# Transformer block with rotary causal attention and a spiking feed-forward branch

A Trainium2 kernel in Tile, and a series of changes to it. Each change is traced through the code, then its result is given.

The kernel normalizes `x` on VectorE and GpSimd, transposes it on TensorE into `xT`, and feeds an attention branch and a feed-forward branch from that one buffer. The q, k, v and feed-forward projections use fp16 high and low parts of both operands, three matmuls per product in `three`, summed in PSUM. Attention runs per group of four heads: `pieces_b` finds row maxima and stores them as extra rows of `qS`, `pieces_c` exponentiates scores and sums values into `pav`, and `pieces_d` applies the output projection, while `pieces_f` runs the feed-forward branch and its spike steps. Every piece gets a time, `events` is sorted by it, and the instructions after the setup are issued in that order, where a new piece may first finish an older one of its group. Semaphores and slots are then assigned automatically from the tiles each instruction reads and writes.

## The inputs

The reference program's inputs, by name, type and shape:

~~~text
L0_attn_x: float32 [16, 1024, 256]
L0_attn_Wq: float32 [256, 256]
L0_attn_bq: float32 [256]
L0_attn_Wk: float32 [256, 256]
L0_attn_bk: float32 [256]
L0_attn_Wv: float32 [256, 256]
L0_attn_bv: float32 [256]
L0_attn_Wo: float32 [256, 256]
L0_attn_bo: float32 [256]
L0_attn_token_positions: int32 [512]
L0_ffn_W_fc: float32 [1024, 256]
L0_ffn_W_proj: float32 [256, 1024]
~~~

## The kernel

This version passes the check below.

~~~python
from contextlib import ExitStack
import numpy as np
import concourse.bass as bass
import concourse.tile as tile
from concourse import mybir
from concourse.masks import make_identity
from concourse._compat import with_exitstack
F32 = mybir.dt.float32
F16 = mybir.dt.float16
BF16 = mybir.dt.bfloat16
AF = mybir.ActivationFunctionType
ALU = mybir.AluOpType
AX = mybir.AxisListType
PSUM = bass.MemoryType.PSUM
DRAM = bass.MemoryType.DRAM
P = 128
H = 16
DK = 16
HD = DK // 2
SLOT = 64
SR = 3 * DK
CR = SR + 2
KR = SR
VW = DK + 1
VT = 32
THETA = 10000.0
EPS = 1e-5
NEG = -float(2**60)
SHIFT = 64.0
WS = 256.0
SCALE = 0.25
BETA = 0.9
THRESHOLD = 1.0
NUM_STEPS = 5
LAG = 1.5
UNTIL = 0.55
@with_exitstack
def tile_block(ctx: ExitStack, tc, x, wqkv, bqk, bv, wo, bo, wfc, wproj, cos, sin, out):
    nc = tc.nc
    B, S, D = x.shape
    F = wfc.shape[1]
    KD = D // P
    KF = F // P
    NC = S // P
    QB = 512
    NQB = S // QB
    CPB = QB // P
    NG = H // 4
    GW = 4 * DK
    const = ctx.enter_context(tc.tile_pool(name="const", bufs=1))
    sb = ctx.enter_context(tc.tile_pool(name="sb", bufs=2))
    ps_s = ctx.enter_context(tc.tile_pool(name="ps_s", bufs=3, space=PSUM))
    ps_o = ctx.enter_context(tc.tile_pool(name="ps_o", bufs=1, space=PSUM))
    dram = ctx.enter_context(tc.tile_pool(name="dram", bufs=1, space=DRAM))
    def load_half(b, i):
        t = sb.tile([P, NC // 2, D], F32, tag="x", bufs=4, name=f"x_{b}_{i}")
        rows = x[b, i * S // 2 : (i + 1) * S // 2, :]
        nc.sync.dma_start(t, rows.rearrange("(c p) d -> p c d", p=P))
        return t
    def load_x(b):
        return [load_half(b, i) for i in range(2)]
    x_first = load_x(0)
    def split_weights(w, n, name):
        k = w.shape[0] // P
        hi = const.tile([P, k, n], F16, name=f"{name}_hi")
        lo = const.tile([P, k, n], F16, name=f"{name}_lo")
        t = sb.tile([P, k, n], F32, tag="qkhl", bufs=1, name=f"{name}_stage")
        nc.sync.dma_start(t, w.rearrange("(k p) n -> p k n", p=P))
        nc.scalar.mul(hi, t, WS)
        nc.vector.scalar_tensor_tensor(
            lo.rearrange("p k n -> p (k n)"), t.rearrange("p k n -> p (k n)"), WS,
            hi.rearrange("p k n -> p (k n)"), ALU.mult, ALU.subtract,
        )
        return hi, lo
    w_qkv = split_weights(wqkv, 3 * D, "wqkv")
    bqk_sb = const.tile([P, 4], F32, name="bqk_sb")
    nc.scalar.dma_start(bqk_sb, bqk)
    cos_sb = const.tile([P, 1, S], F32, name="cos_sb")
    nc.scalar.dma_start(cos_sb[:, 0, :], cos)
    sin_sb = const.tile([P, 1, S], F32, name="sin_sb")
    nc.scalar.dma_start(sin_sb[:, 0, :], sin)
    ident = const.tile([P, P], F32, name="ident")
    make_identity(nc, ident)
    ident16 = const.tile([P, P], F16, name="ident16")
    nc.vector.tensor_copy(ident16, ident)
    identb = const.tile([P, P], BF16, name="identb")
    nc.vector.tensor_copy(identb, ident)
    mask_qk = const.tile([P, P], BF16, name="mask_qk")
    nc.gpsimd.memset(mask_qk, 0.0)
    nc.gpsimd.affine_select(
        out=mask_qk, in_=mask_qk, compare_op=ALU.is_ge, fill=NEG, base=0,
        pattern=[[-1, P]], channel_multiplier=1,
    )
    neg_half = const.tile([P, NC], F32, name="neg_half")
    nc.gpsimd.memset(neg_half, -0.5)
    shift_rows = sb.tile([P, 2, S], F16, tag="ms", bufs=1, name="shift_rows")
    nc.gpsimd.memset(shift_rows, SHIFT)
    scr = []
    for i in range(2):
        pair = []
        for name in "qk":
            t = dram.tile([H, KR, S], F16, name=f"scr_{name}{i}")
            pair.append(t)
        nc.sync.dma_start(
            pair[1][:, 2 * DK :, :], shift_rows
        )
        scr.append(pair)
    w_fc = split_weights(wfc, F, "wfc")
    w_proj = split_weights(wproj, D, "wproj")
    wo_sb = const.tile([P, KD, D], F32, name="wo_sb")
    nc.scalar.dma_start(wo_sb, wo.rearrange("(k p) n -> p k n", p=P))
    bo_sb = const.tile([P, D], F32, name="bo_sb")
    nc.scalar.dma_start(bo_sb, bo.partition_broadcast(P))
    bv_sb = const.tile([P, KD, 1], F32, name="bv_sb")
    nc.scalar.dma_start(bv_sb, bv.rearrange("(k p o) -> p k o", p=P, o=1))
    bv_wide = sb.tile([P, KD, P], F32, tag="ms", bufs=1, name="bv_wide")
    nc.vector.tensor_copy(bv_wide, bv_sb.broadcast_to([P, KD, P]))
    pbo = ps_o.tile([P, D], F32, tag="o", name="pbo")
    for k in range(KD):
        nc.tensor.matmul(
            pbo, lhsT=bv_wide[:, k, :], rhs=wo_sb[:, k, :], start=(k == 0), stop=(k == KD - 1)
        )
    nc.vector.tensor_tensor(bo_sb, pbo, bo_sb, ALU.add)
    v_sb = []
    for i in range(2):
        t = const.tile([P, NC, H * VW + VT - VW], F32, name=f"v_sb{i}")
        nc.gpsimd.memset(t, 1.0)
        v_sb.append(t)
    class Batch:
        def __init__(self, b):
            self.b = b
            self.v = v_sb[b % 2]
            self.attn = [None] * NQB
    def three(out, lhs, rhs, first, last):
        for n, (i, j) in enumerate(((0, 0), (0, 1), (1, 0))):
            nc.tensor.matmul(
                out, lhsT=lhs[i], rhs=rhs[j], start=first and n == 0, stop=last and n == 2
            )
    def pieces_a(st):
        b = st.b
        st.mv, st.rstd = [None] * 2, [None] * 2
        st.qS, st.kS = [None] * NG, [None] * NG
        box = {}
        out_pieces = []
        def norm(i):
            if i == 0:
                st.xT = sb.tile([P, 2, KD, S], F16, tag="xT", name=f"xT_{b}")
            xt = st.x[i]
            n = NC // 2
            stats = sb.tile([P, n, 6], F32, tag="stats", name=f"stats_{b}_{i}")
            mv = sb.tile([P, n, 2], F32, tag="mv", name=f"mv_{b}_{i}")
            for c in range(n):
                nc.vector.bn_stats(stats[:, c, :], xt[:, c, :])
                nc.vector.bn_aggr(mv[:, c, :], stats[:, c, :])
            rstd = sb.tile([P, n], F32, tag="rstd", name=f"rstd_{b}_{i}")
            nc.vector.tensor_scalar(rstd, mv[:, :, 1], EPS, None, ALU.add)
            nc.gpsimd.tensor_tensor(rstd, rstd, neg_half[:, :n], ALU.pow)
            st.mv[i], st.rstd[i] = mv, rstd
        def normed(n):
            xn = sb.tile([P, 2, D], F32, tag="xn", bufs=1, name=f"xn_{b}_{n}")
            for j in range(2):
                i, cc = divmod(2 * n + j, NC // 2)
                nc.vector.tensor_scalar(
                    xn[:, j, :], st.x[i][:, cc, :], st.mv[i][:, cc, 0:1],
                    st.rstd[i][:, cc : cc + 1], ALU.subtract, ALU.mult,
                )
            hl = sb.tile([P, 2, 2, D], F16, tag="xhl", name=f"xhl_{b}_{n}")
            nc.scalar.copy(hl[:, 0], xn)
            nc.gpsimd.tensor_tensor(hl[:, 1], xn, hl[:, 0], ALU.subtract)
            box["xhl", n] = hl
        def turned(n):
            hl = box.pop(("xhl", n))
            pt = ps_o.tile([P, 2, KD, 2, P], F16, tag="o", name=f"pxT_{b}_{n}")
            for part in range(2):
                for k in range(KD):
                    for j in range(2):
                        nc.tensor.transpose(
                            pt[:, part, k, j, :], hl[:, part, j, k * P : (k + 1) * P], ident16
                        )
            nc.scalar.copy(
                st.xT[:, :, :, 2 * n * P : (2 * n + 2) * P].rearrange("p a k t -> p (a k) t"),
                pt.rearrange("p a k j t -> p (a k) (j t)"),
            )
        for n in range(NC // 2):
            stages = [lambda n=n: normed(n), None, lambda n=n: turned(n)]
            if n % (NC // 4) == 0:
                first = stages[0]
                stages = [lambda n=n: norm(n // (NC // 4)), first] + stages[1:]
            out_pieces.append((0.5, stages, "xn", 0))
        def qk(t, half, eo):
            key = t, half
            if eo == 0:
                box[key] = ps_s.tile([P, 2, QB], F32, tag="s", name=f"pqk_{b}_{t}_{half}")
                box["qk", t, half] = sb.tile(
                    [P, 2, QB], F32, tag="qk", name=f"qk_{b}_{t}_{half}"
                )
            pt = box[key]
            col = (2 * t + eo) * P
            cols = slice(half * QB, (half + 1) * QB)
            for k in range(KD):
                three(
                    pt[:, eo, :],
                    [w[:, k, col : col + P] for w in w_qkv],
                    [st.xT[:, part, k, cols] for part in range(2)],
                    k == 0, k == KD - 1,
                )
            nc.scalar.activation(
                box["qk", t, half][:, eo, :], pt[:, eo, :], AF.Identity,
                bias=bqk_sb[:, 2 * t + eo : 2 * t + eo + 1], scale=1.0 / WS,
            )
        def multiplied(t, half):
            r = box["qk", t, half]
            cols = slice(half * QB, (half + 1) * QB)
            ms = sb.tile([P, 2, QB], F32, tag="ms", bufs=1, name=f"ms_{b}_{t}_{half}")
            nc.gpsimd.tensor_tensor(ms, r, sin_sb[:, :, cols].broadcast_to([P, 2, QB]), ALU.mult)
            nc.gpsimd.tensor_tensor(r, r, cos_sb[:, :, cols].broadcast_to([P, 2, QB]), ALU.mult)
            box["ms"] = ms
        def added(t, half):
            r = box.pop(("qk", t, half))
            ms = box.pop("ms")
            nc.vector.tensor_tensor(r[:, 0, :], r[:, 0, :], ms[:, 1, :], ALU.subtract)
            nc.vector.tensor_tensor(r[:, 1, :], ms[:, 0, :], r[:, 1, :], ALU.add)
            box["r", t, half] = r
        def high(t, half):
            if half == 0:
                box["hl", t] = sb.tile([P, 2, 2, S], F16, tag="qkhl", bufs=1, name=f"qkhl_{b}_{t}")
            cols = slice(half * QB, (half + 1) * QB)
            nc.scalar.copy(box["hl", t][:, 0, :, cols], box["r", t, half])
        def low(t, half):
            cols = slice(half * QB, (half + 1) * QB)
            hl = box["hl", t]
            nc.vector.tensor_tensor(
                hl[:, 1, :, cols], box.pop(("r", t, half)), hl[:, 0, :, cols], ALU.subtract
            )
        def stored(t):
            hl = box.pop(("hl", t))
            to = scr[b % 2][t]
            for part in range(2):
                for eo in range(2):
                    at = part * DK + eo * HD
                    nc.sync.dma_start(to[:, at : at + HD, :], hl[:, part, eo, :])
        for t in range(2):
            for half in range(2):
                out_pieces.append((1.3, [lambda t=t, half=half: qk(t, half, 0)], "qk", 1))
                stages = [
                    lambda t=t, half=half: qk(t, half, 1),
                    lambda t=t, half=half: multiplied(t, half),
                    None,
                    lambda t=t, half=half: added(t, half),
                    lambda t=t, half=half: high(t, half),
                    lambda t=t, half=half: low(t, half),
                ]
                if half == 1:
                    stages += [lambda t=t: stored(t)]
                out_pieces.append((1.3, stages, "qk", 1))
        def values(n):
            pv = ps_s.tile([P, 2, QB], F32, tag="s", name=f"pv_{b}_{n}")
            for j in range(2):
                c = 2 * n + j
                for k in range(KD):
                    three(
                        pv[:, 0, j * D : (j + 1) * D],
                        [st.xT[:, part, k, c * P : (c + 1) * P] for part in range(2)],
                        [w[:, k, 2 * D : 3 * D] for w in w_qkv],
                        k == 0, k == KD - 1,
                    )
            nc.scalar.mul(
                st.v[:, 2 * n : 2 * n + 2, : H * VW].rearrange("p c (h w) -> p c h w", w=VW)[
                    :, :, :, :DK
                ],
                pv[:, 0, :].rearrange("p (c h d) -> p c h d", c=2, d=DK),
                1.0 / WS,
            )
        for n in range(NC // 2):
            out_pieces.append((1.3, [lambda n=n: values(n)]))
        return out_pieces
    def load_slots(st, g):
        for t, name, copies in (
            (0, "qS", ((0, 2 * DK, 0), (2 * DK, 3 * DK, 0))),
            (1, "kS", ((0, DK, 0), (DK, SLOT, 0))),
        ):
            rows = scr[st.b % 2][t].rearrange("(g h t) r s -> g t r h s", g=NG, t=2)
            tile_ = sb.tile([P, 2, S], F16, tag=name, bufs=4, name=f"{name}_{st.b}_{g}")
            getattr(st, name)[g] = tile_
            for two in range(2):
                for r0, r1, at in copies:
                    nc.sync.dma_start(
                        tile_[two * SLOT + r0 : two * SLOT + r1, :, :],
                        rows[g, two, at : at + r1 - r0],
                    )
    def pieces_b(st, g):
        unit = st.b * NG + g
        box = {}
        def scores(to, h, c, k0, k1, diagonal):
            two, hp = h % 2, h // 2
            r = slice(SLOT * two, SLOT * two + SR)
            nc.tensor.matmul(
                to,
                lhsT=st.qS[g][r, hp, c * P : (c + 1) * P],
                rhs=st.kS[g][r, hp, k0:k1],
                start=True, stop=not diagonal,
            )
            if diagonal:
                nc.tensor.matmul(
                    to[:, k1 - k0 - P :], lhsT=identb, rhs=mask_qk, start=False, stop=True
                )
        def near(c):
            if c == 0:
                box["nm"] = sb.tile([P, 2, 2, NC], F32, tag="nm", name=f"nm_{unit}")
            w = (c + 1) * P
            for i in range(2):
                t = ps_s.tile([P, 2, QB], F32, tag="s", name=f"pm_{unit}_{c}_{i}")
                for j in range(2):
                    scores(t[:, j, :w], 2 * i + j, c, 0, w, True)
                nc.vector.tensor_reduce(
                    box["nm"][:, :, i, c], t[:, :, :w], axis=AX.X, op=ALU.max, negate=True
                )
        def far(c, i):
            w = (c + 1) * P
            for j in range(2):
                t = ps_s.tile([P, 2 * QB], F32, tag="s", name=f"pm_{unit}_{c}_{i}_{j}")
                scores(t[:, :QB], 2 * i + j, c, 0, QB, False)
                scores(t[:, QB:w], 2 * i + j, c, QB, w, True)
                nc.vector.tensor_reduce(
                    box["nm"][:, j, i, c : c + 1], t[:, :w], axis=AX.X, op=ALU.max, negate=True
                )
        def halves():
            nm = box["nm"].rearrange("p t h c -> p t (h c)")
            hl = sb.tile([P, 2, 2, 2 * NC], F16, tag="nmhl", name=f"nmhl_{unit}")
            nc.vector.tensor_scalar(hl[:, :, 0, :], nm, 1.0 / SHIFT, None, ALU.mult)
            nc.vector.scalar_tensor_tensor(
                hl[:, :, 1, :], nm, 1.0 / SHIFT, hl[:, :, 0, :], ALU.mult, ALU.subtract
            )
            n = 8 * NC
            pt = ps_o.tile([n, P], F16, tag="o", name=f"pnm_{unit}")
            nc.tensor.transpose(pt, hl.rearrange("p t a c -> p (t a c)"), ident16)
            rows = sb.tile([n, P], F16, tag="rows", name=f"rows_{unit}")
            nc.vector.tensor_copy(rows, pt)
            for two in range(2):
                at = SLOT * two + SR
                nc.sync.dma_start(
                    st.qS[g][at : at + 2, :, :].rearrange(
                        "r h (c q) -> r (h c) q", q=P
                    ),
                    rows[two * n // 2 : (two + 1) * n // 2, :],
                )
        todo = [(2 * (c + 1) + 0.3, lambda c=c: near(c)) for c in range(CPB)]
        for c in range(CPB, NC):
            todo += [(c + 1 + 0.3, lambda c=c, i=i: far(c, i)) for i in range(2)]
        return todo, halves
    def pieces_c(st, g):
        unit = st.b * NG + g
        todo = []
        box = {}
        def scores(qb, j):
            off = max(0, j * P - qb * QB)
            weights = []
            for i in range(2):
                t = ps_s.tile([P, 2, QB], F32, tag="s", name=f"ps_{unit}_{qb}_{j}_{i}")
                for two in range(2):
                    r = slice(SLOT * two, SLOT * two + CR)
                    nc.tensor.matmul(
                        t[:, two, off:],
                        lhsT=st.kS[g][r, i, j * P : (j + 1) * P],
                        rhs=st.qS[g][r, i, qb * QB + off : (qb + 1) * QB],
                        start=True, stop=True,
                    )
                w = sb.tile([P, 2, QB], F32, tag="w", bufs=4, name=f"w_{unit}_{qb}_{j}_{i}")
                nc.scalar.activation(w[:, :, off:], t[:, :, off:], AF.Exp, scale=SCALE)
                if j * P >= qb * QB:
                    d = w[:, :, off : off + P]
                    nc.gpsimd.affine_select(
                        out=d, in_=d, compare_op=ALU.is_ge, fill=0.0, base=0,
                        pattern=[[0, 2], [1, P]], channel_multiplier=-1,
                    )
                weights.append(w)
            box[qb, j] = weights
        def values(qb, j):
            weights = box.pop((qb, j))
            off = max(0, j * P - qb * QB)
            last = (qb + 1) * CPB - 1
            if j == 0:
                box[qb] = ps_o.tile([P, QB], F32, tag="av", name=f"pav_{unit}_{qb}")
            for h in range(4):
                at = (4 * g + h) * VW
                nc.tensor.matmul(
                    box[qb][VT * h : VT * (h + 1), off:],
                    lhsT=st.v[:, j, at : at + VT],
                    rhs=weights[h // 2][:, h % 2, off:],
                    start=(j == 0),
                    stop=(j == last),
                )
            if j == last:
                avT = sb.tile([P, QB], F32, tag="avT", name=f"avT_{unit}_{qb}")
                nc.scalar.copy(avT, box[qb])
                box[qb] = avT
        def divided(qb):
            avT = box.pop(qb)
            if g == 0:
                st.attn[qb] = sb.tile(
                    [P, CPB, D], F32, tag="attn", bufs=3, name=f"attn_{st.b}_{qb}"
                )
            pt = ps_o.tile([P, CPB * 4, VT], F32, tag="o", name=f"pat_{unit}_{qb}")
            for c in range(CPB):
                nc.tensor.transpose(
                    pt[:, 4 * c : 4 * c + 4, :].rearrange("p h s -> p (h s)"),
                    avT[:, c * P : (c + 1) * P],
                    ident,
                )
            inv = sb.tile([P, CPB * 4, 1], F32, tag="inv", name=f"inv_{unit}_{qb}")
            nc.vector.reciprocal(inv, pt[:, :, DK : DK + 1])
            nc.vector.tensor_tensor(
                st.attn[qb][:, :, g * GW : (g + 1) * GW].rearrange("p c (h d) -> p c h d", d=DK),
                pt[:, :, :DK].rearrange("p (c h) d -> p c h d", h=4),
                inv.rearrange("p (c h) o -> p c h o", h=4).broadcast_to([P, CPB, 4, DK]),
                ALU.mult,
            )
        for qb in range(NQB):
            for j in range((qb + 1) * CPB):
                n = QB - max(0, j * P - qb * QB)
                todo.append((
                    n / QB * 1.8,
                    lambda qb=qb, j=j: scores(qb, j),
                    lambda qb=qb, j=j: values(qb, j),
                    (lambda qb=qb: divided(qb)) if j == (qb + 1) * CPB - 1 else None,
                ))
        return todo
    def pieces_d(st):
        box = {}
        def turned(c):
            i, cc = divmod(c, CPB)
            pt = ps_o.tile([P, KD, P], F32, tag="o", name=f"paT_{st.b}_{c}")
            for k in range(KD):
                nc.tensor.transpose(pt[:, k, :], st.attn[i][:, cc, k * P : (k + 1) * P], ident)
            aT = sb.tile([P, KD, P], F32, tag="aT", name=f"aT_{st.b}_{c}")
            nc.scalar.copy(aT, pt)
            box[c] = aT
        def projected(c):
            aT = box.pop(c)
            po = ps_o.tile([P, D], F32, tag="o", name=f"po_{st.b}_{c}")
            for k in range(KD):
                nc.tensor.matmul(
                    po, lhsT=aT[:, k, :], rhs=wo_sb[:, k, :],
                    start=(k == 0), stop=(k == KD - 1),
                )
            i, cc = divmod(c, NC // 2)
            nc.vector.tensor_tensor(st.x[i][:, cc, :], po, st.x[i][:, cc, :], ALU.add)
            if cc == NC // 2 - 1:
                rows = out[st.b, i * S // 2 : (i + 1) * S // 2, :]
                nc.sync.dma_start(rows.rearrange("(c p) d -> p c d", p=P), st.x[i])
        return [
            (1.1, [lambda c=c: turned(c), lambda c=c: projected(c)], "aT", 1) for c in range(NC)
        ]
    def pieces_f(st):
        T = 256
        FH = KF // 2
        box = {}
        def hidden(t, half, pair):
            if pair == 0:
                box["ph"] = ps_s.tile([P, FH, T], F32, tag="s", name=f"ph_{st.b}_{t}_{half}")
            ph = box["ph"]
            for f in range(2 * pair, 2 * pair + 2):
                at = (half * FH + f) * P
                for k in range(KD):
                    three(
                        ph[:, f, :],
                        [w[:, k, at : at + P] for w in w_fc],
                        [st.xT[:, part, k, t * T : (t + 1) * T] for part in range(2)],
                        k == 0, k == KD - 1,
                    )
            if pair == 1:
                r = sb.tile([P, FH, T], F32, tag="relu", bufs=1, name=f"relu_{st.b}_{t}_{half}")
                nc.scalar.activation(r, ph, AF.Relu, scale=1.0 / WS)
                box["r", t, half] = r
        def squared(t, half):
            r = box.pop(("r", t, half))
            hT = sb.tile([P, 2, FH, T], F16, tag="hT", bufs=3, name=f"hT_{st.b}_{t}_{half}")
            box["h", t, half] = hT
            h = sb.tile([P, FH, T], F32, tag="h", bufs=1, name=f"h_{st.b}_{t}_{half}")
            nc.gpsimd.tensor_tensor(h, r, r, ALU.mult)
            nc.scalar.activation(hT[:, 0], r, AF.Square)
            nc.gpsimd.tensor_tensor(hT[:, 1], h, hT[:, 0], ALU.subtract)
        def project(t, cc, part):
            if cc == 0 and part == 0:
                box[t] = ps_s.tile([P, 2, QB], F32, tag="s", name=f"py_{st.b}_{t}")
            hT = box["h", t, part]
            n = KF // 2
            for f in range(part * n, (part + 1) * n):
                three(
                    box[t][:, cc, :D],
                    [hT[:, i, f % FH, cc * P : (cc + 1) * P] for i in range(2)],
                    [w[:, f, :] for w in w_proj],
                    f == 0, f == KF - 1,
                )
            if cc == T // P - 1 and part == 1:
                n = T // P
                y = sb.tile([P, n, D], F32, tag="y", bufs=1, name=f"y_{st.b}_{t}")
                nc.scalar.mul(y, box[t][:, :, :D], 1.0 / WS)
                box["y", t] = y
        def xs(t):
            i, tt = divmod(t, S // 2 // T)
            n = T // P
            return st.x[i][:, tt * n : (tt + 1) * n, :]
        def spikes(t, step):
            n = T // P
            shape = [P, n, D]
            y = box["y", t]
            if step == 0:
                nc.gpsimd.tensor_tensor(
                    xs(t), xs(t), bo_sb.rearrange("p (o d) -> p o d", o=1).broadcast_to(shape),
                    ALU.add,
                )
                count = sb.tile(shape, F32, tag="count", bufs=1, name=f"count_{st.b}_{t}")
                nc.vector.tensor_scalar(count, y, THRESHOLD, None, ALU.is_gt)
                box["s", t] = (y, 1.0, ALU.is_gt, count)
                return
            mem, sign, over, count = box["s", t]
            m = sb.tile(shape, F32, tag="m", bufs=1, name=f"m_{st.b}_{t}_{step}")
            nc.vector.scalar_tensor_tensor(m, mem, sign * BETA, y, ALU.mult, ALU.add)
            neg = sb.tile(shape, F32, tag="neg", name=f"neg_{st.b}_{t}_{step}")
            nc.vector.scalar_tensor_tensor(neg, mem, sign * THRESHOLD, m, over, ALU.subtract)
            nc.vector.scalar_tensor_tensor(count, neg, -THRESHOLD, count, ALU.is_lt, ALU.add)
            box["s", t] = (neg, -1.0, ALU.is_lt, count)
            if step == NUM_STEPS - 1:
                nc.vector.scalar_tensor_tensor(
                    xs(t), count, 1.0 / NUM_STEPS, xs(t), ALU.mult, ALU.add
                )
                box.pop(("s", t))
                box.pop(("y", t))
        todo = []
        for t in range(S // T):
            for half in range(2):
                for pair in range(2):
                    stages = [lambda t=t, half=half, pair=pair: hidden(t, half, pair)]
                    if pair == 1:
                        stages.append(lambda t=t, half=half: squared(t, half))
                    todo.append((1.3, stages, "relu", 0))
        late = []
        for t in range(S // T):
            for cc in range(T // P):
                for part in range(2):
                    stages = [lambda t=t, cc=cc, part=part: project(t, cc, part)]
                    if cc == T // P - 1 and part == 1:
                        stages += [
                            lambda t=t, s=s: spikes(t, s) for s in range(NUM_STEPS)
                        ]
                    late.append((1.3, stages, "y", 0) if len(stages) > 1 else (1.3, stages))
        n = 2 * 2
        order = []
        for t in range(S // T + 1):
            a = todo[t * n : (t + 1) * n]
            bb = late[(t - 1) * n : t * n] if t > 0 else []
            for i in range(n):
                if i < len(a):
                    order.append(a[i])
                if i < len(bb):
                    order.append(bb[i])
        return order
    batches = [Batch(b) for b in range(B)]
    events = []
    def at(time, what):
        events.append((time, len(events), what))
    running = {}
    class Chain:
        def __init__(self, piece):
            _, self.stages, *self.group = piece
            self.at = 0
        def run(self, until):
            if self.at == 0 and self.group:
                name, others = self.group
                chains = running.setdefault(name, [])
                while len(chains) > others:
                    chains.pop(0).run(99)
                chains.append(self)
            while self.at < min(until, len(self.stages)):
                stage = self.stages[self.at]
                self.at += 1
                if stage is not None:
                    stage()
    UNIT = 1.0 / NG
    STEP = UNIT / 12
    AHEAD = 1.5 * STEP
    def levelled(lead, until, rest):
        n_lead, n_rest = (sum(p[0] for p in pieces) for pieces in (lead, rest))
        total = n_lead + n_rest
        out_, done = [], 0.0
        for p in lead:
            out_.append((until * done / n_lead, p))
            done += p[0]
        done = 0.0
        for p in rest:
            early = total - n_lead / until if n_lead else total
            t = done / early if early > 0 else until + 1
            if t > until:
                t = (done + n_lead) / total
            out_.append((t, p))
            done += p[0]
        return out_
    def put(pieces, begin, length):
        for t, piece in pieces:
            chain = Chain(piece)
            for n in range(len(chain.stages)):
                at(begin + length * t + n * STEP, lambda chain=chain, n=n: chain.run(n + 1))
    def put_even(pieces, begin, length):
        put(levelled([], 0.5, pieces), begin, length)
    for b in range(B):
        st = batches[b]
        for g in range(NG):
            t0 = b + g * UNIT
            bs, last = pieces_b(st, g)
            begin = t0 - UNIT - AHEAD
            at(begin - 2.5 * STEP, lambda st=st, g=g: load_slots(st, g))
            total, done = sum(w for w, _ in bs), 0.0
            for w, what in bs:
                at(begin + UNIT * done / total, what)
                done += w
            at(begin + UNIT, last)
            cs = pieces_c(st, g)
            total, done = sum(c[0] for c in cs), 0.0
            for cost, scores, values, divided in cs:
                t = t0 + UNIT * done / total
                done += cost
                at(t, scores)
                at(t + LAG * STEP, values)
                if divided:
                    at(t + (LAG + 1) * STEP, divided)
    st = batches[0]
    st.x = x_first
    put_even(pieces_a(st), -0.7, 0.3)
    f0 = pieces_f(st)
    n0 = len(f0) // 3
    put_even(f0[:n0], -UNIT - AHEAD, UNIT + AHEAD)
    for b in range(B):
        st = batches[b]
        lead = []
        d = pieces_d(batches[b - 1]) if b > 0 else []
        if b + 1 < B:
            halves = batches[b + 1].x = [None] * 2
            def load(i, b=b, halves=halves):
                halves[i] = load_half(b + 1, i)
            loads = [(0.0, [lambda i=i, load=load: load(i)]) for i in range(2)]
            n = len(d) // 2
            lead = d[:n] + [(2.5, [])] + loads[:1] + d[n:] + [(2.5, [])] + loads[1:]
            lead += [(1.0, [])] * 4
            lead += pieces_a(batches[b + 1])
        else:
            lead = d
        put(levelled(lead, UNTIL if b + 1 < B else 0.3, f0[n0:] if b == 0 else pieces_f(st)), b, 1.0)
    d = pieces_d(batches[-1])
    put_even(d[: len(d) // 2], B - UNIT * 0.5, UNIT * 0.4)
    put_even(d[len(d) // 2 :], B + 3 * STEP, UNIT * 0.3)
    events.sort(key=lambda e: e[:2])
    for _, _, what in events:
        what()
def kernel(**inputs):
    import concourse.bacc as _bacc
    from concourse.bass_utils import run_bass_kernel_spmd as _run
    def turned(name):
        return np.asarray(inputs[name]).T
    def by_parity(a):
        a = a.reshape(*a.shape[:-1], H, HD, 2)
        return np.moveaxis(a, -1, -3).reshape(*a.shape[:-3], H * DK)
    x = np.ascontiguousarray(inputs["L0_attn_x"])
    B, S, D = x.shape
    inv_freq = np.float32(1.0) / np.power(
        np.float32(THETA), np.arange(0, DK, 2, dtype=np.float32) / np.float32(DK)
    )
    angles = inv_freq[:, None] * np.arange(S, dtype=np.float32)
    bqk = [by_parity(np.asarray(inputs[f"L0_attn_b{c}"])).reshape(2, P) for c in "qk"]
    given = {
        "x": x,
        "wqkv": np.concatenate(
            [by_parity(turned(f"L0_attn_W{c}")) for c in "qk"] + [turned("L0_attn_Wv")], axis=1
        ),
        "bqk": np.concatenate(bqk).T,
        "bv": np.asarray(inputs["L0_attn_bv"]),
        "wo": turned("L0_attn_Wo"),
        "bo": np.asarray(inputs["L0_attn_bo"]),
        "wfc": turned("L0_ffn_W_fc"),
        "wproj": turned("L0_ffn_W_proj"),
        "cos": np.tile(np.cos(angles), (H, 1)),
        "sin": np.tile(np.sin(angles), (H, 1)),
    }
    nc = _bacc.Bacc("TRN2", target_bir_lowering=False, num_devices=1)
    arrays, args = {}, []
    for name, a in given.items():
        a = np.ascontiguousarray(a, dtype=a.dtype)
        arrays[f"in_{name}_dram"] = a
        args.append(
            nc.dram_tensor(
                f"in_{name}_dram", a.shape, mybir.dt.from_np(a.dtype), kind="ExternalInput"
            ).ap()
        )
    args.append(nc.dram_tensor("out_0_dram", (B, S, D), F32, kind="ExternalOutput").ap())
    with tile.TileContext(nc, schedule_with_timeline_sim=True) as tc:
        tile_block(tc, *args)
    r = _run(nc, [arrays], core_ids=[0])
    return r.results[0]["out_0_dram"]
~~~

## The check

Each version is built for the chip and then run in the instruction-level simulator with its race detector on. The run must end, and the outputs must be finite and agree with the reference within bounds. A version can fail by a data race (a PSUM bank conflict among them), a semaphore race, a deadlock, NaN or inf, wrong values, a read of memory that it has not written, or a refusal by the build. The simulator fills memory that was never written with NaN and refuses most reads of bytes that still belong to an earlier tile. Tile gives a tile its slot at its first write; tiles of one tag take their slots in the order in which the code first writes them, while other ready work may be reordered; a deadlock over slots is found when the kernel is built.

## Change 1, to the kernel above

~~~diff
--- before.py
+++ after.py
@@ -199,7 +199,7 @@
             cols = slice(half * QB, (half + 1) * QB)
             for k in range(KD):
                 three(
-                    pt[:, eo, :],
+                    pt,
                     [w[:, k, col : col + P] for w in w_qkv],
                     [st.xT[:, part, k, cols] for part in range(2)],
                     k == 0, k == KD - 1,
~~~

In `qk`, the matmuls issued through `three` now take the whole tile `pt` as their output instead of `pt[:, eo, :]`, while the activation still reads `pt[:, eo, :]`. Two things are to be checked: whether the output `pt` matches the `QB` columns of the moving operand and stays within one PSUM bank, and whether `pt[:, eo, :]` holds the finished sums for that `eo` when the activation reads it.

`box[key]` is made at `eo == 0` as `ps_s.tile([P, 2, QB], F32, tag="s", ...)`, so `pt` has 2 × 512 = 1024 columns, 4096 bytes per partition. `three` hands it unchanged to `nc.tensor.matmul` as the output. The moving operand is `st.xT[:, part, k, cols]`, and `cols = slice(half * QB, (half + 1) * QB)` takes 512 columns. A matmul makes one output column per moving column, so 512 are computed and 1024 are named. The tile also covers two banks of 2 KiB, while the PSUM page of the Trainium skill gives one matmul output a single bank.

The activation reads `pt[:, eo, :]`, 512 columns, into `box["qk", t, half][:, eo, :]`, 512 columns as well, so its own shapes agree. It stands after the `k` loop, however, and the sums it names come from matmuls that cannot be built. The first of them, in `qk(0, 0, 0)` with `k` 0, is refused as it is issued, before any activation of `qk` is reached.

Verdict: the build refuses it.

Result: the version was refused by the build.

~~~text
AssertionError: matmul output free dimension mismatch: expected 512 (rhs free dimension), but got 1024
  line 579, in run: stage()
  line 244, in <lambda>: out_pieces.append((1.3, [lambda t=t, half=half: qk(t, half, 0)], "qk", 1))
  line 201, in qk: three(
  line 136, in three: nc.tensor.matmul(
~~~

## Change 2, to the kernel above

~~~diff
--- before.py
+++ after.py
@@ -32,8 +32,14 @@
 BETA = 0.9
 THRESHOLD = 1.0
 NUM_STEPS = 5
-LAG = 1.5
+LAG = 2.0
 UNTIL = 0.55
+AVTAG = "av"
+OB = 1
+YTAG = "s"
+VTAG = "s"
+QTAG = "s"
+AH = 2.0
 @with_exitstack
 def tile_block(ctx: ExitStack, tc, x, wqkv, bqk, bv, wo, bo, wfc, wproj, cos, sin, out):
     nc = tc.nc
@@ -50,7 +56,7 @@
     const = ctx.enter_context(tc.tile_pool(name="const", bufs=1))
     sb = ctx.enter_context(tc.tile_pool(name="sb", bufs=2))
     ps_s = ctx.enter_context(tc.tile_pool(name="ps_s", bufs=3, space=PSUM))
-    ps_o = ctx.enter_context(tc.tile_pool(name="ps_o", bufs=1, space=PSUM))
+    ps_o = ctx.enter_context(tc.tile_pool(name="ps_o", bufs=OB, space=PSUM))
     dram = ctx.enter_context(tc.tile_pool(name="dram", bufs=1, space=DRAM))
     def load_half(b, i):
         t = sb.tile([P, NC // 2, D], F32, tag="x", bufs=4, name=f"x_{b}_{i}")
@@ -189,8 +195,8 @@
             out_pieces.append((0.5, stages, "xn", 0))
         def qk(t, half, eo):
             key = t, half
+            box[key] = (ps_s if QTAG == "s" else ps_o).tile([P, QB], F32, tag=QTAG, name=f"pqk_{b}_{t}_{half}_{eo}")
             if eo == 0:
-                box[key] = ps_s.tile([P, 2, QB], F32, tag="s", name=f"pqk_{b}_{t}_{half}")
                 box["qk", t, half] = sb.tile(
                     [P, 2, QB], F32, tag="qk", name=f"qk_{b}_{t}_{half}"
                 )
@@ -199,13 +205,13 @@
             cols = slice(half * QB, (half + 1) * QB)
             for k in range(KD):
                 three(
-                    pt[:, eo, :],
+                    pt,
                     [w[:, k, col : col + P] for w in w_qkv],
                     [st.xT[:, part, k, cols] for part in range(2)],
                     k == 0, k == KD - 1,
                 )
             nc.scalar.activation(
-                box["qk", t, half][:, eo, :], pt[:, eo, :], AF.Identity,
+                box["qk", t, half][:, eo, :], pt, AF.Identity,
                 bias=bqk_sb[:, 2 * t + eo : 2 * t + eo + 1], scale=1.0 / WS,
             )
         def multiplied(t, half):
@@ -254,7 +260,7 @@
                     stages += [lambda t=t: stored(t)]
                 out_pieces.append((1.3, stages, "qk", 1))
         def values(n):
-            pv = ps_s.tile([P, 2, QB], F32, tag="s", name=f"pv_{b}_{n}")
+            pv = (ps_s if VTAG == "s" else ps_o).tile([P, 1, QB], F32, tag=VTAG, name=f"pv_{b}_{n}")
             for j in range(2):
                 c = 2 * n + j
                 for k in range(KD):
@@ -380,7 +386,7 @@
             off = max(0, j * P - qb * QB)
             last = (qb + 1) * CPB - 1
             if j == 0:
-                box[qb] = ps_o.tile([P, QB], F32, tag="av", name=f"pav_{unit}_{qb}")
+                box[qb] = ps_o.tile([P, QB], F32, tag=AVTAG, name=f"pav_{unit}_{qb}")
             for h in range(4):
                 at = (4 * g + h) * VW
                 nc.tensor.matmul(
@@ -482,7 +488,7 @@
             nc.gpsimd.tensor_tensor(hT[:, 1], h, hT[:, 0], ALU.subtract)
         def project(t, cc, part):
             if cc == 0 and part == 0:
-                box[t] = ps_s.tile([P, 2, QB], F32, tag="s", name=f"py_{st.b}_{t}")
+                box[t] = (ps_s if YTAG == "s" else ps_o).tile([P, 2, D], F32, tag=YTAG, name=f"py_{st.b}_{t}")
             hT = box["h", t, part]
             n = KF // 2
             for f in range(part * n, (part + 1) * n):
@@ -579,7 +585,7 @@
                     stage()
     UNIT = 1.0 / NG
     STEP = UNIT / 12
-    AHEAD = 1.5 * STEP
+    AHEAD = AH * STEP
     def levelled(lead, until, rest):
         n_lead, n_rest = (sum(p[0] for p in pieces) for pieces in (lead, rest))
         total = n_lead + n_rest
~~~

The change gives each `eo` in `qk` its own `[P, QB]` PSUM tile, shrinks the `pv` and `py` tiles, names tags by constants, and raises `LAG` to 2.0 and `AHEAD` to 2.0 `STEP`. Two things are to be checked: whether the two `cc` groups of `py`, now in one bank, keep their sums across each other's `start`, and whether the later `values` still release `w` slots without a circular wait.

`py` is `[P, 2, D]` with `D` 256: 2048 bytes, one bank. `late` loops over `cc` outside and `part` inside, and `start` is true only at `f == 0`, in `part` 0. So `cc` 0 runs through `f == KF - 1` before `cc` 1 issues its `start`; accesses to one bank of one tile keep code order. By the PSUM page of the Trainium skill that `start` clears the written-bits of the bank and leaves its data. The finished sums of `cc` 0 stay until `nc.scalar.mul(y, ...)` reads both halves after the last matmul.

`w` has four slots and each `scores` call takes two, so a call waits for the `values` two calls back. Those read their own `w` pair, `st.v` and `pav`. A full-width call spans 1.8 / 16.2 of 12 `STEP`, 1.33, and the 384-column one 1.0. `scores(qb, 2)` thus stands at least 2.33 `STEP` after `scores(qb, 0)`, and `values(qb, 0)` only 2.0 after it. `pav` is opened first, in its own tag "av", after the previous copy. Some waits, such as that of `scores(0, 3)` at 3.0 `STEP` for `values(0, 1)` at 3.33, point forward in code order. Those `values` need only the `w` pair of an earlier `scores` call and an open `pav`, and ready work may be reordered, so none closes a circle.

Verdict: it passes the check.

Result: the version passed the check.

## Change 3, on top of change 2

~~~diff
--- before.py
+++ after.py
@@ -34,11 +34,14 @@
 NUM_STEPS = 5
 LAG = 2.0
 UNTIL = 0.55
-AVTAG = "av"
-OB = 1
-YTAG = "s"
-VTAG = "s"
-QTAG = "s"
+AVTAG = "o"
+OB = 2
+YTAG = "o"
+VTAG = "o"
+QTAG = "o"
+CS = False
+PH1 = False
+SBF = 3
 AH = 2.0
 @with_exitstack
 def tile_block(ctx: ExitStack, tc, x, wqkv, bqk, bv, wo, bo, wfc, wproj, cos, sin, out):
@@ -55,7 +58,7 @@
     GW = 4 * DK
     const = ctx.enter_context(tc.tile_pool(name="const", bufs=1))
     sb = ctx.enter_context(tc.tile_pool(name="sb", bufs=2))
-    ps_s = ctx.enter_context(tc.tile_pool(name="ps_s", bufs=3, space=PSUM))
+    ps_s = ctx.enter_context(tc.tile_pool(name="ps_s", bufs=SBF, space=PSUM))
     ps_o = ctx.enter_context(tc.tile_pool(name="ps_o", bufs=OB, space=PSUM))
     dram = ctx.enter_context(tc.tile_pool(name="dram", bufs=1, space=DRAM))
     def load_half(b, i):
@@ -362,17 +365,26 @@
             off = max(0, j * P - qb * QB)
             weights = []
             for i in range(2):
-                t = ps_s.tile([P, 2, QB], F32, tag="s", name=f"ps_{unit}_{qb}_{j}_{i}")
+                w = sb.tile([P, 2, QB], F32, tag="w", bufs=4, name=f"w_{unit}_{qb}_{j}_{i}")
+                t = None
                 for two in range(2):
+                    if CS:
+                        t1 = ps_o.tile([P, QB], F32, tag="o", name=f"ps_{unit}_{qb}_{j}_{i}_{two}")
+                    else:
+                        if t is None:
+                            t = ps_s.tile([P, 2, QB], F32, tag="s", name=f"ps_{unit}_{qb}_{j}_{i}")
+                        t1 = t[:, two]
                     r = slice(SLOT * two, SLOT * two + CR)
                     nc.tensor.matmul(
-                        t[:, two, off:],
+                        t1[:, off:],
                         lhsT=st.kS[g][r, i, j * P : (j + 1) * P],
                         rhs=st.qS[g][r, i, qb * QB + off : (qb + 1) * QB],
                         start=True, stop=True,
                     )
-                w = sb.tile([P, 2, QB], F32, tag="w", bufs=4, name=f"w_{unit}_{qb}_{j}_{i}")
-                nc.scalar.activation(w[:, :, off:], t[:, :, off:], AF.Exp, scale=SCALE)
+                    if CS:
+                        nc.scalar.activation(w[:, two, off:], t1[:, off:], AF.Exp, scale=SCALE)
+                if not CS:
+                    nc.scalar.activation(w[:, :, off:], t[:, :, off:], AF.Exp, scale=SCALE)
                 if j * P >= qb * QB:
                     d = w[:, :, off : off + P]
                     nc.gpsimd.affine_select(
@@ -462,22 +474,28 @@
         FH = KF // 2
         box = {}
         def hidden(t, half, pair):
-            if pair == 0:
-                box["ph"] = ps_s.tile([P, FH, T], F32, tag="s", name=f"ph_{st.b}_{t}_{half}")
-            ph = box["ph"]
+            if PH1:
+                ph = ps_o.tile([P, 2, T], F32, tag="o", name=f"ph_{st.b}_{t}_{half}_{pair}")
+            else:
+                if pair == 0:
+                    box["ph"] = ps_s.tile([P, FH, T], F32, tag="s", name=f"ph_{st.b}_{t}_{half}")
+                ph = box["ph"]
             for f in range(2 * pair, 2 * pair + 2):
                 at = (half * FH + f) * P
                 for k in range(KD):
                     three(
-                        ph[:, f, :],
+                        ph[:, f - 2 * pair if PH1 else f, :],
                         [w[:, k, at : at + P] for w in w_fc],
                         [st.xT[:, part, k, t * T : (t + 1) * T] for part in range(2)],
                         k == 0, k == KD - 1,
                     )
-            if pair == 1:
-                r = sb.tile([P, FH, T], F32, tag="relu", bufs=1, name=f"relu_{st.b}_{t}_{half}")
+            if pair == 0:
+                box["r", t, half] = sb.tile([P, FH, T], F32, tag="relu", bufs=1, name=f"relu_{st.b}_{t}_{half}")
+            r = box["r", t, half]
+            if PH1:
+                nc.scalar.activation(r[:, 2 * pair : 2 * pair + 2], ph, AF.Relu, scale=1.0 / WS)
+            elif pair == 1:
                 nc.scalar.activation(r, ph, AF.Relu, scale=1.0 / WS)
-                box["r", t, half] = r
         def squared(t, half):
             r = box.pop(("r", t, half))
             hT = sb.tile([P, 2, FH, T], F16, tag="hT", bufs=3, name=f"hT_{st.b}_{t}_{half}")
~~~

The change moves the `pav`, `py`, `pv` and `pqk` tiles to tag "o" with two slots, and adds switches, left off, for one-bank tiles in scores and `hidden`. Two things are to be checked: whether the long-held `pav` and `py` can finish without a later "o" tile, and whether `box["r", t, half]`, now made at `pair == 0`, is the tile that `squared` reads.

Banks: `ps_s` takes 3 × 2 and "o" takes 2 × 1, eight in all. `CS` and `PH1` are false, so score tiles and `ph` stay in tag "s". `py` reads `hT`, and `order` places every `hidden` piece of a `t` ahead of `project(t, 0, 0)`; `squared` between them uses no PSUM. Once `py` has its slot it therefore needs no "o" tile that comes later, and it frees the slot after `nc.scalar.mul(y, ...)`. `pav` reads `weights`, which come from "s" tiles, and `values(qb, last)` copies it to `avT` ahead of `values(qb + 1, 0)`. While `pav` keeps one slot, `py` and the short transposes and projections pass through the other in code order, including those that a later "s" tile depends on. No circle closes.

`hidden` makes `box["r", t, half]` at `pair == 0`, and at `pair == 1` fetches it by the same key. Its first write is `nc.scalar.activation(r, ph, AF.Relu, scale=1.0 / WS)`, still at `pair == 1`. `squared` pops that key, so it reads the tile that was written.

Verdict: it passes the check.

Result: the version passed the check.

## Change 4, on top of change 3

~~~diff
--- before.py
+++ after.py
@@ -35,13 +35,14 @@
 LAG = 2.0
 UNTIL = 0.55
 AVTAG = "o"
-OB = 2
+OB = 8
 YTAG = "o"
 VTAG = "o"
 QTAG = "o"
-CS = False
-PH1 = False
-SBF = 3
+CS = True
+PH1 = True
+SBF = 0
+BS = True
 AH = 2.0
 @with_exitstack
 def tile_block(ctx: ExitStack, tc, x, wqkv, bqk, bv, wo, bo, wfc, wproj, cos, sin, out):
@@ -58,7 +59,7 @@
     GW = 4 * DK
     const = ctx.enter_context(tc.tile_pool(name="const", bufs=1))
     sb = ctx.enter_context(tc.tile_pool(name="sb", bufs=2))
-    ps_s = ctx.enter_context(tc.tile_pool(name="ps_s", bufs=SBF, space=PSUM))
+    ps_s = None if SBF == 0 else ctx.enter_context(tc.tile_pool(name="ps_s", bufs=SBF, space=PSUM))
     ps_o = ctx.enter_context(tc.tile_pool(name="ps_o", bufs=OB, space=PSUM))
     dram = ctx.enter_context(tc.tile_pool(name="dram", bufs=1, space=DRAM))
     def load_half(b, i):
@@ -313,6 +314,24 @@
                 nc.tensor.matmul(
                     to[:, k1 - k0 - P :], lhsT=identb, rhs=mask_qk, start=False, stop=True
                 )
+        if BS:
+            box["nm"] = None
+        def block(heads, c, part):
+            if box["nm"] is None:
+                box["nm"] = sb.tile([P, 2, 2, NC], F32, tag="nm", name=f"nm_{unit}")
+                box["nm2"] = sb.tile([P, 2, 2, NC - CPB], F32, tag="nm2", name=f"nm2_{unit}")
+            k0 = part * QB
+            k1 = min((c + 1) * P, k0 + QB)
+            diagonal = k1 == (c + 1) * P
+            n, w = len(heads), k1 - k0
+            t = ps_o.tile([P, QB], F32, tag="o", name=f"pm_{unit}_{c}_{part}_{heads[0]}")
+            for m, h in enumerate(heads):
+                scores(t[:, m * w : (m + 1) * w], h, c, k0, k1, diagonal)
+            two, i = heads[0] % 2, heads[0] // 2
+            to = box["nm"][:, two, i : i + n, c] if part == 0 else box["nm2"][:, two, i : i + n, c - CPB]
+            nc.vector.tensor_reduce(
+                to, t[:, : n * w].rearrange("p (n w) -> p n w", n=n), axis=AX.X, op=ALU.max, negate=True
+            )
         def near(c):
             if c == 0:
                 box["nm"] = sb.tile([P, 2, 2, NC], F32, tag="nm", name=f"nm_{unit}")
@@ -334,6 +353,8 @@
                     box["nm"][:, j, i, c : c + 1], t[:, :w], axis=AX.X, op=ALU.max, negate=True
                 )
         def halves():
+            if BS:
+                nc.vector.tensor_tensor(box["nm"][:, :, :, CPB:], box["nm"][:, :, :, CPB:], box["nm2"], ALU.min)
             nm = box["nm"].rearrange("p t h c -> p t (h c)")
             hl = sb.tile([P, 2, 2, 2 * NC], F16, tag="nmhl", name=f"nmhl_{unit}")
             nc.vector.tensor_scalar(hl[:, :, 0, :], nm, 1.0 / SHIFT, None, ALU.mult)
@@ -353,9 +374,17 @@
                     ),
                     rows[two * n // 2 : (two + 1) * n // 2, :],
                 )
-        todo = [(2 * (c + 1) + 0.3, lambda c=c: near(c)) for c in range(CPB)]
-        for c in range(CPB, NC):
-            todo += [(c + 1 + 0.3, lambda c=c, i=i: far(c, i)) for i in range(2)]
+        if BS:
+            todo = []
+            for c in range(NC):
+                for part in range(c // CPB + 1):
+                    w = min((c + 1) * P - part * QB, QB)
+                    for heads in ([(0, 2), (1, 3)] if 2 * w <= QB else [(0,), (1,), (2,), (3,)]):
+                        todo.append((len(heads) * w / P + 0.6, lambda h=heads, c=c, part=part: block(h, c, part)))
+        else:
+            todo = [(2 * (c + 1) + 0.3, lambda c=c: near(c)) for c in range(CPB)]
+            for c in range(CPB, NC):
+                todo += [(c + 1 + 0.3, lambda c=c, i=i: far(c, i)) for i in range(2)]
         return todo, halves
     def pieces_c(st, g):
         unit = st.b * NG + g
~~~

The change drops `ps_s`, puts every PSUM tile in tag "o" with eight slots, and replaces `near` and `far` with `block`, whose partial results `halves` merges. Two things are to be checked: whether score tiles, `pav` and `py` can be first written in code order without a circular wait, and whether `box["nm"]` merged with `box["nm2"]` holds the negated maximum for every head and chunk.

Each `scores` call takes four "o" tiles, each freed by its own `AF.Exp` once `w` has a slot. Four `w` slots hold two calls, so a call waits for the `values` two calls back, which need their written `w` pair and `pav`. `values(qb, 0)` stands 2 `STEP` after `scores(qb, 0)` and `scores(qb, 2)` at least 2.33, so that `pav` is opened earlier. `py` reads `hT` from `hidden` pieces set ahead of `project(t, 0, 0)`. Only `pav` needs later "o" tiles, and it is copied before `values(qb + 1, 0)`: one slot of eight is pinned, and seven turn over in code order.

With `S` 1024, `block` runs part 0 for `c` 0 to 7 and part 1 for `c` 4 to 7, each naming heads 0 to 3 once. A pair such as `(0, 2)` needs `2 * w <= QB`, one bank; the first head, mask included, is done before the second one's `start`, which clears no data. So `nm` gets all 32 columns and `nm2` all 16. `ALU.min` of two negated maxima is the negated maximum over both parts.

Verdict: it passes the check.

Result: the version passed the check.

## Change 5, on top of change 3

~~~diff
--- before.py
+++ after.py
@@ -381,10 +381,8 @@
                         rhs=st.qS[g][r, i, qb * QB + off : (qb + 1) * QB],
                         start=True, stop=True,
                     )
-                    if CS:
-                        nc.scalar.activation(w[:, two, off:], t1[:, off:], AF.Exp, scale=SCALE)
-                if not CS:
-                    nc.scalar.activation(w[:, :, off:], t[:, :, off:], AF.Exp, scale=SCALE)
+                w = sb.tile([P, 2, QB], F32, tag="w", bufs=4, name=f"w_{unit}_{qb}_{j}_{i}")
+                nc.scalar.activation(w[:, :, off:], t[:, :, off:], AF.Exp, scale=SCALE)
                 if j * P >= qb * QB:
                     d = w[:, :, off : off + P]
                     nc.gpsimd.affine_select(
@@ -398,7 +396,7 @@
             off = max(0, j * P - qb * QB)
             last = (qb + 1) * CPB - 1
             if j == 0:
-                box[qb] = ps_o.tile([P, QB], F32, tag=AVTAG, name=f"pav_{unit}_{qb}")
+                box[qb] = ps_o.tile([P, QB], F32, tag="av", name=f"pav_{unit}_{qb}")
             for h in range(4):
                 at = (4 * g + h) * VW
                 nc.tensor.matmul(
~~~

The change makes the `w` tile again after the score matmuls, runs one `AF.Exp` over both heads regardless of `CS`, and returns `pav` to tag "av". Two things are to be checked: whether the `w` that `AF.Exp` writes is the one appended to `weights`, with the earlier unwritten `w` needing no slot, and whether `ps_s` and both tags of `ps_o` fit the eight PSUM banks.

`scores` makes a `w` at the head of the `i` loop and another after the two matmuls, which rebinds the name. `CS` is false, so `t` is the "s" tile that both matmuls filled. `AF.Exp`, `affine_select` and `weights.append(w)` all use the second `w`. A tile gets its slot at its first write, and no instruction writes the first one, so the four slots of tag "w" serve the same two tiles per call. This place holds.

For the banks, `ps_s` has `bufs=SBF`, 3, and its largest tiles, such as `[P, 2, QB]` in F32, are 4096 bytes: 3 × 2 = 6 banks. `ps_o` has `bufs=OB`, 2, and that depth applies to each of its tags. Tag "o" takes 2 × 1 banks. `pav` is now requested with `tag="av"`, which adds a second tag of 2 × 1 banks. `ps_o` therefore asks for 4 banks, 8 KiB per partition. The Trainium skill's PSUM page counts 8 banks per partition, of which `ps_s` leaves 2. Six and four make ten, so `ps_o` cannot be placed and the kernel is not built.

Verdict: the build refuses it.

Result: the version was refused by the build.

~~~text
ValueError: Not enough space for pool "ps_o" with 8 kb per partition, max_allocated=0 in MemoryType.PSUM. There was 2 banks left
  Pool allocated at kernel.py:62
  line 718, in kernel: tile_block(tc, *args)
~~~
